# A change to a kernel

A Trainium2 kernel in Tile for eight cores. Each change is traced through the code before it is run; then its result is given, and at the end why.

## The inputs

From the reference program:

~~~python
kernel_name = 'mk_decoder_postln_d1_seqx_r4_85ff9e'
~~~

The reference program's inputs, by name, type and shape, before any split over the cores:

~~~text
x: bfloat16 [32, 128, 256]
ctx_1024: bfloat16 [32, 128, 256]
L0_attn_W_in: bfloat16 [1024, 256]
L0_attn_W_conv: bfloat16 [512, 1, 4]
L0_attn_b_conv: bfloat16 [512]
L0_attn_W_x: bfloat16 [32, 512]
L0_attn_W_dt: bfloat16 [512, 512]
L0_attn_b_dt: bfloat16 [512]
L0_attn_W_out: bfloat16 [256, 512]
L0_attn_A_log: bfloat16 [512, 16]
L0_attn_D: bfloat16 [512]
L0_xattn_w_q: bfloat16 [256, 256]
L0_xattn_b_q: bfloat16 [256]
L0_xattn_w_k: bfloat16 [256, 256]
L0_xattn_b_k: bfloat16 [256]
L0_xattn_w_v: bfloat16 [256, 256]
L0_xattn_b_v: bfloat16 [256]
L0_xattn_w_o: bfloat16 [256, 256]
L0_xattn_b_o: bfloat16 [256]
L0_ffn_w1: bfloat16 [1024, 256]
L0_ffn_b1: bfloat16 [1024]
L0_ffn_w2: bfloat16 [256, 1024]
L0_ffn_b2: bfloat16 [256]
~~~

## The kernel

This version passes the check below.

~~~python
import concourse.bass as bass
import concourse.tile as tile
from concourse import mybir
from concourse.replica_groups import PhysicalAddress, get_dma_mask_from_physical, logical_to_physical_core_id
BF = mybir.dt.bfloat16
FP16 = mybir.dt.float16
F32 = mybir.dt.float32
I32 = mybir.dt.int32
I8 = mybir.dt.int8
U8 = mybir.dt.uint8
AF = mybir.ActivationFunctionType
ALU = mybir.AluOpType
AX = mybir.AxisListType
ET = mybir.EngineType
GROUPS = [list(range(8))]
ATT_ORDER = '''
Yeh:2 A1a:0 A1a:1 A1b:0 A1c:0 V:0 A1d:0 Ypm:2 A1b:1 A1e:0 Ve:0 A1c:1 A1d:1 Yg:2 A1e:1 A1f:0
A1a:2 A1f:1 A2a:0 A1b:2 A1a:3 A2b:0 A1c:2 A1d:2 A2c:0 A1b:3 A1e:2 Bm:0:0 A1c:3 A2d:0 A1d:3 A1f:2
Bm:0:1 A1e:3 A2e:0 A2a:2 A2a:1 A1f:3 A2b:2 B:0:0 A2b:1 A2a:3 Br:0:0 A2c:1 B:0:1 A2d:1 Bm:1:0 A2e:1
A2c:2 Br:0:1 B:1:0 A2d:2 Br:1:0 A2b:3 C1a:0 Bm:1:1 B:1:1 A2e:2 Bm:2:0 Br:1:1 A2c:3 B:2:0 A2d:3 C1b:0
Bm:2:1 Br:2:0 B:2:1 C1a:1 V:2 Br:2:1 Cm:0:0 C2:0:0 Ve:2 V:3 E:0:0 C1b:1 Cm:0:1 C2:0:1 A2e:3 Bm:3:1
S:0:0 E:0:1 B:3:1 Ve:3 Bm:3:0 S:0:1 Br:3:1 B:3:0 C1a:2 Br:3:0 Cm:1:0 C2:1:0 D1a:0 E:1:0 C1b:2 Cm:1:1
C2:1:1 D1b:0 C1a:3 D1c:0 S:1:0 E:1:1 Cm:2:0 V:1 C1b:3 D2a:0 C2:2:0 Ve:1 Cm:2:1 S:1:1 C2:2:1 D2b:0
E:2:0 D2c:0 D1a:1 E:2:1 S:2:0 Cm:3:1 D1b:1 D1c:1 C2:3:1 D2d:0 S:2:1 D2a:1 Cm:3:0 E:3:1 D2e:0 D2h:0
D2f:0 C2:3:0 D2g:0 D2b:1 D1a:2 E:3:0 D2n:0 D1b:2 D1c:2 D2j:0 D2i:0 D1a:3 D2a:2 D2c:1 D1b:3 D2b:2
D1c:3 D2c:2 D2d:1 D2a:3 D2e:1 D2f:1 D2d:2 D2b:3 D2g:1 D2e:2 D2c:3 D2h:2 D2f:2 D2h:1 D2g:2 D2d:3
D2n:1 D2e:3 D2n:2 D2f:3 D2j:1 D2i:1 D2g:3 D2h:3 D2j:2 D2i:2 D2i:3 D2n:3 D2j:3
'''
def input_shard_spec():
    b = ("core_a", "core_b", "hbm")
    return {"x": (b, None, None), "ctx_1024": (b, None, None),
            "L0_ffn_w1": (b, None), "L0_ffn_w2": (b, None), "L0_ffn_b2": (b,)}
def kernel(tc, ins, outs):
    nc = tc.nc
    out = outs[0]
    pe, dve, act, pool, sp = nc.tensor, nc.vector, nc.scalar, nc.gpsimd, nc.sync
    with (
        tc.sbuf_pool(name="c", bufs=1) as C,
        tc.sbuf_pool(name="w", bufs=2) as W,
    ):
        manual = tc.manual_schedule(engines={ET.PE, ET.Activation, ET.DVE, ET.Pool})
        manual.__enter__()
        start_pool = tc.psum_pool(name="ps", bufs=8)
        PS = start_pool.__enter__()
        def misc0(shape, dt=F32):
            return PS.tile(shape, dt, name="s")
        xT = C.tile([128, 2, 2, 256], BF, name="xT")
        winT = C.tile([128, 2, 1024], BF, name="winT")
        wdtT = C.tile([128, 4, 512], BF, name="wdtT")
        wxT = C.tile([128, 4, 16], BF, name="wxT")
        woutT = C.tile([128, 4, 256], BF, name="woutT")
        ctxT = C.tile([128, 2, 512], BF, name="ctxT")
        x_sb = C.tile([128, 4, 256], BF, name="x_sb")
        wconv = C.tile([128, 4, 4], BF, name="wconv")
        alog = C.tile([128, 4, 16], BF, name="alog")
        vec0 = C.tile([4, 128], BF, name="vec0")
        vec = C.tile([16, 128], BF, name="vec")
        wq = C.tile([128, 2, 256], BF, name="wq")
        wk = C.tile([128, 2, 256], BF, name="wk")
        wv = C.tile([128, 2, 256], BF, name="wv")
        wo = C.tile([128, 2, 256], BF, name="wo")
        rows = C.tile([1, 4, 256], BF, name="rows")
        w1 = C.tile([128, 256], BF, name="w1")
        w2 = C.tile([32, 1024], BF, name="w2")
        b2bc = C.tile([128, 32], BF, name="b2bc")
        W_in = ins["L0_attn_W_in"]
        for u in range(2):
            act.dma_start(x_sb[u * 64:(u + 1) * 64], ins["x"][:, :, :].rearrange("b (k u) c -> u k b c", u=2)[u])
        act.dma_start(wconv[:], ins["L0_attn_W_conv"][:, :, :].rearrange("(o p) u k -> p o (u k)", p=128))
        act.dma_start(vec0[:], ins["L0_attn_b_conv"][:].rearrange("(o p) -> o p", p=128))
        act.dma_start(alog[:], ins["L0_attn_A_log"][:, :].rearrange("(o p) n -> p o n", p=128))
        for h in range(2):
            sp.dma_start_transpose(winT[:, :, h * 512:(h + 1) * 512], W_in[h * 512:(h + 1) * 512, :])
        sp.dma_start_transpose(wdtT[:, :, 0:256], ins["L0_attn_W_dt"][0:256, :])
        sp.dma_start_transpose(wdtT[:, :, 256:512], ins["L0_attn_W_dt"][256:512, :])
        sp.dma_start_transpose(wxT[:], ins["L0_attn_W_x"][16:32, :])
        for i, (n, k) in enumerate((("L0_attn_b_dt", 4), ("L0_attn_D", 4), ("L0_ffn_b1", 8))):
            sp.dma_start(vec[4 * i:4 * i + k, :], ins[n][:].rearrange("(o p) -> o p", p=128))
        sp.dma_start(w1[:], ins["L0_ffn_w1"][:, :])
        sp.dma_start(w2[:], ins["L0_ffn_w2"][:, :])
        sp.dma_start(b2bc[:], ins["L0_ffn_b2"][:].rearrange("(u c) -> u c", u=1).to_broadcast((128, 32)))
        sp.dma_start_transpose(ctxT[:], ins["ctx_1024"][:, :, :].rearrange("b t c -> (b t) c"))
        sp.dma_start_transpose(woutT[:], ins["L0_attn_W_out"][:, :])
        for t, n in ((wk, "w_k"), (wv, "w_v"), (wq, "w_q"), (wo, "w_o")):
            sp.dma_start(t[:], ins["L0_xattn_" + n][:, :].rearrange("(o p) c -> p o c", p=128))
        for i, n in enumerate(("b_q", "b_k", "b_v", "b_o")):
            sp.dma_start(rows[0:1, i, :], ins["L0_xattn_" + n][:].rearrange("(u c) -> u c", u=1))
        idf = C.tile([128, 128], F32, name="idf")
        idb = C.tile([128, 128], BF, name="idb")
        idk = C.tile([128, 64], BF, name="idk")
        onesf = C.tile([128, 128], F32, name="onesf")
        onesb = C.tile([1, 512], BF, name="onesb")
        zero = C.tile([128, 512], BF, name="zero")
        maskq = C.tile([128, 4, 128], BF, name="maskq")
        maskk = C.tile([128, 4, 128], BF, name="maskk")
        xpad = C.tile([128, 3, 2, 4, 66], BF, name="xpad")
        xnat = C.tile([128, 4, 132], BF, name="xnat")
        hhs = [C.tile([128, 1025], BF, name=f"hh{i}") for i in range(3)]
        dve.memset(zero[:], 0.0)
        pool.memset(onesf[:], 1.0)
        pool.affine_select(idb[:], onesf[:], pattern=[[1, 128]], compare_op=ALU.is_equal, fill=0.0, base=0, channel_multiplier=-1)
        pool.memset(xpad[:, :, :, :, 0:2], 0.0)
        pool.memset(xnat[:, :, 0:4], 0.0)
        for u in range(2):
            s = slice(u * 64, (u + 1) * 64)
            pool.tensor_copy(idk[s], idb[s, s])
        pool.affine_select(idf[:], onesf[:], pattern=[[1, 128]], compare_op=ALU.is_equal, fill=0.0, base=0, channel_multiplier=-1)
        for t in hhs:
            pool.memset(t[:, 0:1], 0.0)
        pool.memset(onesb[:], 1.0)
        neghalf = C.tile([128, 1], F32, name="neghalf")
        pool.memset(neghalf[:], -0.5)
        c1024 = C.tile([128, 1], F32, name="c1024")
        pool.memset(c1024[:], 1024.0)
        eps = C.tile([128, 1], F32, name="eps")
        pool.memset(eps[:], 1.0e-5)
        euler = C.tile([128, 16], F32, name="euler")
        pool.memset(euler[:], 2.718281828459045)
        tbl = C.tile([128, 1], F32, name="tbl")
        act.activation(tbl[:], zero[:, 0:1], AF.Silu)
        pw = misc0([128, 512])
        def warm(n):
            for _ in range(n):
                pe.matmul(pw[:], zero[:, 0:128], zero[:], start=True, stop=True)
        warm(7)
        xps = misc0([128, 2, 4, 128], BF)
        for c in range(2):
            for b in range(4):
                pe.transpose(xps[:, c, b, :], x_sb[:, b, c * 128:(c + 1) * 128], idb[:])
        xTv = xT[:].rearrange("p c u (b k) -> p c b u k", b=4)
        for c in range(2):
            src = xps[:, c].rearrange("p b (u k) -> p b u k", u=2)
            dve.tensor_copy(xTv[:, c], src)
        vecT = C.tile([128, 20], F32, name="vecT")
        wcf = C.tile([128, 4, 4], F32, name="wcf")
        dconv = C.tile([128, 3, 4, 128], BF, name="dconv")
        dve.tensor_copy(wcf[:], wconv[:])
        for k in range(4):
            dve.tensor_scalar(dconv[:, 0, k, :], idb[:], wcf[:, 0, k:k + 1], None, ALU.mult)
        for k in range(4):
            pool.tensor_scalar(dconv[:, 1, k, :], idb[:], wcf[:, 1, k:k + 1], 1.0, ALU.mult, ALU.mult)
        for k in range(4):
            pool.tensor_scalar(dconv[:, 2, k, :], idb[:], wcf[:, 2, k:k + 1], 1.0, ALU.mult, ALU.mult)
        Aneg = [C.tile([128, n], F32, name=f"Aneg{n}") for n in (16, 48)]
        pool.tensor_tensor(Aneg[0][:], euler[:], alog[:, 0, :], ALU.pow)
        pool.tensor_scalar(Aneg[0][:], Aneg[0][:], -1.0, 1.0, ALU.mult, ALU.mult)
        xs = C.tile([128, 4, 4, 2, 64], BF, name="xs")
        g = C.tile([128, 4, 512], BF, name="g")
        TAPS = (((1, 2), (0, 1), (1, 1), (0, 0)), ((0, 1), (1, 1), (0, 0), (1, 0)))
        def xin(d):
            ps = misc0([128, 512])
            for c in range(2):
                pe.matmul(ps[:], winT[:, c, d * 128:(d + 1) * 128], xT[:, c].rearrange("p u t -> p (u t)"), start=(c == 0), stop=(c == 1))
            if d < 3:
                (dve.tensor_copy if d == 2 else act.copy)(xpad[:, d, :, :, 2:66], ps[:].rearrange("p (u b k) -> p u b k", u=2, b=4))
            else:
                dve.tensor_copy(xnat[:, :, 4:132].rearrange("p b (k u) -> p u b k", u=2), ps[:].rearrange("p (u b k) -> p u b k", u=2, b=4))
        def conv(d):
            out_v = xs[:, d].rearrange("p b u k -> p u b k")
            if d < 3:
                ps = misc0([128, 512])
                for u in range(2):
                    for k, (s, sh) in enumerate(TAPS[u]):
                        pe.matmul(ps[:, u * 256:(u + 1) * 256], dconv[:, d, k, :], xpad[:, d, s, :, 2 - sh:66 - sh], start=(k == 0 and u == 0), stop=(k == 3 and u == 1))
                act.activation(out_v, ps[:].rearrange("p (u b k) -> p u b k", u=2, b=4), AF.Silu, bias=vecT[:, d:d + 1])
            else:
                acc = W.tile([128, 4, 128], F32, name="acc", bufs=1)
                dve.tensor_scalar(acc[:], xnat[:, :, 1:129], wcf[:, d, 0:1], None, ALU.mult)
                for k in range(1, 4):
                    dve.scalar_tensor_tensor(acc[:], xnat[:, :, 1 + k:129 + k], wcf[:, d, k:k + 1], acc[:], ALU.mult, ALU.add)
                return lambda: act.activation(out_v, acc[:].rearrange("p b (k u) -> p u b k", u=2), AF.Silu, bias=vecT[:, d:d + 1])
        def res(d):
            ps = misc0([128, 512])
            for c in range(2):
                pe.matmul(ps[:], winT[:, c, 512 + d * 128:640 + d * 128], xT[:, c].rearrange("p u t -> p (u t)"), start=(c == 0), stop=(c == 1))
            act.activation(g[:, d, :], ps[:], AF.Silu)
        def dtmm(ps, d, k):
            pe.matmul(ps.rearrange("p (u b k) -> p u b k", u=2, b=4), wdtT[:, k, d * 128:(d + 1) * 128], xs[:, k].rearrange("p b u k -> p u b k"), start=(k == 0), stop=(k == 3))
        wall = C.tile([128, 8, 644], BF, name="wall")
        w18 = C.tile([128, 256], I8, name="w18")
        w28 = C.tile([32, 1024], I8, name="w28")
        w1q = C.tile([128, 256], BF, name="w1q")
        w2q = C.tile([32, 1024], BF, name="w2q")
        w1s = C.tile([128, 2], F32, name="w1s")
        w2s = C.tile([32, 2], F32, name="w2s")
        dd = C.tile([32, 2, 32], F32, name="dd")
        pay = C.tile([128, 644], BF, name="pay")
        def ffn_scales():
            dve.tensor_reduce(w1s[:, 0:1], w1[:], AX.X, ALU.max, apply_absolute_value=True)
            dve.tensor_reduce(w2s[:, 0:1], w2[:], AX.X, ALU.max, apply_absolute_value=True)
            for s in (w1s, w2s):
                dve.tensor_scalar(s[:, 0:1], s[:, 0:1], 1.0e-8, 1.0 / 127.0, ALU.max, ALU.mult)
                dve.reciprocal(s[:, 1:2], s[:, 0:1])
            dve.tensor_copy(pay[:, 512:514].bitcast(F32), w1s[:, 0:1])
            for i in range(2):
                dve.tensor_scalar(dd[:, i, :], idf[0:32, 0:32], w2s[:, i:i + 1], None, ALU.mult)
        def ffn_quant(step):
            if step == 0:
                pool.tensor_scalar(w18[:], w1[:], w1s[:, 1:2], 1.0, ALU.mult, ALU.mult)
                pool.tensor_copy(w1q[:], w18[:])
            else:
                pool.tensor_scalar(w28[:], w2[:], w2s[:, 1:2], 1.0, ALU.mult, ALU.mult)
                pool.tensor_scalar(w2q[:], w28[:], w2s[:, 0:1], 1.0, ALU.mult, ALU.mult)
        for d in (0, 3, 1, 2):
            xin(d)
            if d == 0:
                psv = misc0([128, 20], BF)
                pe.transpose(psv[:, 0:4], vec0[:], idb[0:4, 0:4])
                dve.tensor_copy(vecT[:, 0:4], psv[:, 0:4])
        conv(0), conv(1)
        c3 = conv(3)
        ffn_scales()
        ffn_quant(0), ffn_quant(1)
        conv(2)
        res(0), res(1)
        c3()
        dtp = [misc0([128, 512])[:] for _ in range(2)]
        for k in range(2):
            dtmm(dtp[0], 0, k)
        res(2), res(3)
        for k in range(2, 4):
            dtmm(dtp[0], 0, k)
        pe.transpose(psv[:, 4:20], vec[:], idb[0:16, 0:16])
        dve.tensor_copy(vecT[:, 4:20], psv[:, 4:20])
        Bs = C.tile([128, 4, 4, 4], BF, name="Bs")
        diagB = C.tile([128, 4, 16, 64], BF, name="diagB", tag="bigB")
        bsum = C.tile([128, 4], F32, name="bsum")
        dsum = C.tile([64, 4, 64], BF, name="dsum")
        def mk_diag(eng, q):
            eng.tensor_tensor(diagB[:, q], idk[:].unsqueeze(1).to_broadcast((128, 16, 64)),
                              Bs[:, q].rearrange("p b n -> p (b n)").unsqueeze(2).to_broadcast((128, 16, 64)), ALU.mult)
        dtv = C.tile([128, 4, 3, 256], F32, name="dtv", tag="bigA")
        uu = C.tile([128, 4, 4, 2, 64], BF, name="uu")
        uT = C.tile([128, 4, 4, 128], BF, name="uT")
        for d in range(4):
            if d == 1:
                for k in range(4):
                    dtmm(dtp[1], 1, k)
            elif d > 1:
                dtp.append(misc0([128, 512])[:])
                for k in range(4):
                    dtmm(dtp[d], d, k)
            act.activation(dtv[:, d, 0:2, :].rearrange("p u t -> p (u t)"), dtp[d], AF.Softplus, bias=vecT[:, 4 + d:5 + d])
        ps = misc0([128, 4, 16])
        for b in range(4):
            for k in range(4):
                pe.matmul(ps[:, b, :], xs[:, k, b].rearrange("p u k -> p (u k)"), wxT[:, k, :], start=(k == 0), stop=(k == 3))
        dve.tensor_copy(Bs[:].rearrange("p g b n -> p b g n"), ps[:].rearrange("p b (g n) -> p b g n", g=4))
        mk_diag(pool, 0)
        for q in range(1, 4):
            mk_diag(pool, q)
        def u_mul(d):
            dve.tensor_tensor(uu[:, d].rearrange("p b u k -> p u b k"), dtv[:, d, 0:2, :].rearrange("p u (b k) -> p u b k", b=4), xs[:, d].rearrange("p b u k -> p u b k"), ALU.mult)
            dve.tensor_tensor(dtv[:, d, 2, :], dtv[:, d, 0, :], dtv[:, d, 1, :], ALU.add)
            dve.memset(dtv[:, d].rearrange("p s (b k) -> p s b k", b=4)[:, 0:3:2, :, 0:1], 1.0e30)
        def u_transpose(d, ps):
            for b in range(4):
                pe.transpose(ps[:, b, :], uu[:, d, b].rearrange("p u k -> p (u k)"), idb[:])
        u_mul(0)
        ps = misc0([128, 4, 128], BF)
        u_transpose(0, ps)
        dve.tensor_copy(uT[:, 0], ps[:])
        dve.tensor_reduce(bsum[:], Bs[:].rearrange("p g b n -> p b g n"), AX.XY, ALU.add)
        dve.tensor_tensor(dsum[:], idk[0:64].unsqueeze(1).to_broadcast((64, 4, 64)),
                          bsum[0:64].unsqueeze(2).to_broadcast((64, 4, 64)), ALU.mult)
        warm(6)
        for d in range(1, 4):
            u_mul(d)
        dD = C.tile([128, 4, 128], BF, name="dD")
        for d in range(4):
            pool.tensor_scalar(dD[:, d, :], idb[:], vecT[:, 8 + d:9 + d], 1.0, ALU.mult, ALU.mult)
        wps = {}
        def ffn_weights(step):
            if step == 0:
                wps[0] = ps = scan_misc([128, 512], BF)
                for c in range(2):
                    pe.transpose(ps[:, c * 128:(c + 1) * 128], w1q[:, c * 128:(c + 1) * 128], idb[:])
                for f in range(8):
                    pe.transpose(ps[:, 256 + f * 32:288 + f * 32], w2q[:, f * 128:(f + 1) * 128], idb[0:32, 0:32])
            elif step == 1:
                dve.tensor_copy(pay[:, 0:512], wps[0][:])
                wps[1] = ps = scan_misc([128, 2, 32])
                pe.matmul(ps[:].rearrange("p i c -> p (i c)"), onesf[0:32, :], dd[:].rearrange("p i c -> p (i c)"), start=True, stop=True)
            else:
                ps = wps[1]
                dve.tensor_copy(pay[:, 514:578].bitcast(F32), ps[:, 0, :])
                dve.tensor_tensor(pay[:, 578:642].bitcast(F32), ps[:, 1, :], b2bc[:], ALU.mult)
                with tc.collective(replica_groups=GROUPS, shared_outs=[wall[:]], sems=1) as cc:
                    (recv,) = cc.sems
                    inc = cc.remote_dma_broadcast_einops(wall[:], pay[:], remote_sem=recv, repeat="R p f -> S p R f")
                    cc.wait_inc(recv, inc, acquire=[wall[:]])
        pool.memset(pay[:, 642:644], 0.0)
        wqp = C.tile([128, 2, 16, 32], BF, name="wqp")
        wkp = C.tile([128, 2, 16, 32], BF, name="wkp")
        bqp = C.tile([1, 16, 32], BF, name="bqp")
        bkp = C.tile([1, 16, 32], BF, name="bkp")
        va = C.tile([128, 4, 16, 17], BF, name="va")
        kT = C.tile([128, 4, 512], BF, name="kT")
        msel = [C.tile([128, 4, 4, 32], BF, name=f"msel{i}") for i in range(2)]
        def pool_prep(step):
            hd = lambda t: t.rearrange("p (h e) -> p h e", h=16)
            if step == 0:
                for t in (wkp, bkp, bqp):
                    pool.memset(t[:], 0.0)
            elif step == 1:
                pool.memset(wqp[:], 0.0)
                pool.tensor_copy(bkp[:, :, 0:16], hd(rows[:, 1, :]))
                pool.memset(bkp[:, :, 16:17], -1.0)
            elif step == 2:
                for c in range(2):
                    pool.tensor_copy(wkp[:, c, :, 0:16], hd(wk[:, c, :]))
            elif step == 3:
                for c in range(2):
                    pool.tensor_scalar(wqp[:, c, :, 0:16], hd(wq[:, c, :]), 0.25, 1.0, ALU.mult, ALU.mult)
                pool.tensor_scalar(bqp[:, :, 0:16], hd(rows[:, 0, :]), 0.25, 1.0, ALU.mult, ALU.mult)
            elif step == 4:
                pool.memset(va[:], 1.0)
            elif step in (6, 9):
                pool.memset(msel[step // 9][:], 0.0)
            elif step == 10:
                zv = zero[:].rearrange("p (g u k) -> p g u k", g=4, u=2)
                pool.affine_select(maskk[:].rearrange("p g (u k) -> p g u k", u=2), zv, pattern=[[0, 4], [1, 2], [2, 64]], compare_op=ALU.is_ge, fill=-1.0e9, base=0, channel_multiplier=-1)
            elif step == 5:
                pool.memset(sel0[:], 0.0)
                pool.memset(sel0[0:1, :], 1.0)
                pool.memset(borow[:], 0.0)
            elif step in (7, 8):
                u = step - 7
                q = slice(u * 64, u * 64 + 64)
                z = zero[:].rearrange("p (g t) -> p g t", g=4)
                pool.affine_select(maskq[q], z[q], pattern=[[0, 4], [-1, 128]], compare_op=ALU.is_ge, fill=-1.0e9, base=u, channel_multiplier=2)
        def scan_misc(shape, dt=F32):
            return PM.tile(shape, dt, name="pk", bufs=1)
        kps = {}
        bcol = C.tile([128, 10], F32, name="bcol")
        bvc = C.tile([128, 2], BF, name="bvc")
        sel0 = C.tile([128, 128], BF, name="sel0")
        borow = C.tile([128, 256], BF, name="borow")
        bps = {}
        def bias_prep(step):
            if step == 0:
                bps[0] = ps = scan_misc([128, 10])
                for i, t in enumerate((bqp, bkp)):
                    for gr in range(4):
                        pe.matmul(ps[:, 4 * i + gr:4 * i + gr + 1], t[:, gr * 4:gr * 4 + 4, :].rearrange("p h e -> p (h e)"), onesb[:, 0:1], start=True, stop=True)
                for c in range(2):
                    pe.matmul(ps[:, 8 + c:9 + c], rows[:, 2, c * 128:(c + 1) * 128], onesb[:, 0:1], start=True, stop=True)
            elif step == 1:
                dve.tensor_copy(bcol[:], bps[0][:])
                dve.tensor_copy(bvc[:], bcol[:, 8:10])
                bps[1] = ps = scan_misc([1, 256])
                for c in range(2):
                    pe.matmul(ps[:], bvc[:, c:c + 1], wo[:, c, :], start=(c == 0), stop=False)
                pe.matmul(ps[:], onesb[:, 0:1], rows[:, 3, :], start=False, stop=True)
            else:
                dve.tensor_copy(borow[0:1, :], bps[1][:])
        def kmm(gr, tag):
            kps[gr] = ps = PM.tile([128, 512], F32, name=tag, bufs=2 if tag == "pa" else 1)
            for c in range(2):
                pe.matmul(ps[:], wkp[:, c, gr * 4:gr * 4 + 4, :].rearrange("p h e -> p (h e)"), ctxT[:, c, :], start=(c == 0), stop=(c == 1))
        def kev(gr):
            act.activation(kT[:, gr, :], kps[gr][:], AF.Identity, bias=bcol[:, 4 + gr:5 + gr])
        def vals(b):
            ps = misc([128, 256])
            for c in range(2):
                pe.matmul(ps[:], ctxT[:, c, b * 128:(b + 1) * 128], wv[:, c, :], start=(c == 0), stop=(c == 1))
            act.copy(va[:, b, :, 0:16], ps[:].rearrange("p (h e) -> p h e", h=16))
        yg = C.tile([128, 4, 4, 2, 64], BF, name="yg")
        N = 16
        dA, b0p, b1p, ehs, yps = {}, {}, {}, {}, {}
        def exps(i):
            d, q = divmod(i, 4)
            dA[i] = W.tile([128, 3, 4, 4, 64], BF, name="dA", bufs=4)
            for n in range(4):
                col = (d * 16 + q * 4 + n) if d == 0 else ((d - 1) * 16 + q * 4 + n)
                act.activation(dA[i][:, :, :, n, :], dtv[:, d].rearrange("p s (b k) -> p s b k", b=4), AF.Exp, scale=Aneg[min(d, 1)][:, col:col + 1])
        def bmm(i, u):
            d, q = divmod(i, 4)
            if u:
                b1p[i] = big()
                if i in (2, 3):
                    for _ in range(2):
                        pe.matmul(b1p[i][:, 0, :], zero[:, 0:128], zero[:], start=True, stop=True)
            else:
                b0p[i] = [PM.tile([128, 512], F32, name="pa") for _ in range(2)]
                if i >= 13:
                    for t in b0p[i][:1]:
                        pe.matmul(t[:], zero[:, 0:128], zero[:], start=True, stop=True)
            for b in range(4):
                o = slice((b % 2) * 256, (b % 2) * 256 + 256)
                dst = b1p[i][:, b // 2, o] if u else b0p[i][b // 2][:, o]
                s = slice(u * 64, u * 64 + 64)
                pe.matmul(dst, uT[s, d, b, :], diagB[s, q, b * 4:(b + 1) * 4, :].rearrange("p n k -> p (n k)"), start=(b % 2 == 0), stop=(u == 0 and b % 2 == 1))
        def ab(i):
            t = W.tile([128, 2, 512], BF, name="ab")
            for h in range(2):
                dve.tensor_tensor(t[:, h, :], dA[i][:, 1, 2 * h:2 * h + 2].rearrange("p b n k -> p (b n k)"), b0p[i][h][:], ALU.mult)
                pe.matmul(b1p[i][:, h, :], idb[:], t[:, h, :], start=False, stop=True)
        def scan(i):
            dve.tensor_tensor_scan(hhs[i % 3][:, 1:1025], dA[i][:, 2].rearrange("p b n k -> p (b n k)"),
                                   b1p[i][:].rearrange("p i f -> p (i f)"), 0.0, ALU.mult, ALU.add)
            ehs[i] = W.tile([128, 4, 4, 64], BF, name="eh")
            w = 4 if i < N - 2 else 2
            for b in range(0, 4, w):
                pool.tensor_tensor(ehs[i][:, b:b + w].rearrange("p b n k -> p (b n k)"), dA[i][:, 0, b:b + w].rearrange("p b n k -> p (b n k)"),
                                   hhs[i % 3][:, b * 256:(b + w) * 256], ALU.mult)
        def ysum(i):
            d, q = divmod(i, 4)
            if q == 0:
                halves = ((0, 4, "py"),) if d < 3 else ((0, 2, "py"), (2, 4, "pk"))
                yps[d] = [(slice(lo, hi), PM.tile([128, 2, hi - lo, 64], F32, name=name, bufs=1)) for lo, hi, name in halves]
            for k in range(len(yps[d])):
                ysum_part(i, k)
        def ysum_part(i, part):
            d, q = divmod(i, 4)
            bs, ps = yps[d][part]
            if q == 0:
                pe.matmul(ps[:], dD[:, d, :], xs[:, d, bs].rearrange("p b u k -> p u b k"), start=True, stop=False)
                for b in range(bs.start, bs.stop):
                    pe.matmul(ps[:, 0, b - bs.start, :], uT[0:64, d, b, :], dsum[:, b, :], start=False, stop=False)
            hv = hhs[i % 3][:, 1:1025].rearrange("p (b n k) -> p b n k", b=4, n=4)
            for n in range(4):
                pe.matmul(ps[:, 1], idb[:], hv[:, bs, n, :], start=False, stop=False)
            for n in range(4):
                pe.matmul(ps[:, 0], idb[:], ehs[i][:, bs, n, :], start=False, stop=(q == 3 and n == 3))
        def gate(d, part):
            bs, ps = yps[d][part]
            dve.tensor_tensor(yg[:, d, bs].rearrange("p b u k -> p u b k"), ps[:], g[:, d].rearrange("p (u b k) -> p u b k", u=2, b=4)[:, :, bs], ALU.mult)
        def last_scan(b):
            i, o = N - 1, b * 256
            dve.tensor_tensor_scan(hhs[i % 3][:, 1 + o:513 + o], dA[i][:, 2, b:b + 2].rearrange("p b n k -> p (b n k)"),
                                   b1p[i][:, b // 2, :], 0.0, ALU.mult, ALU.add)
        def last_even(b):
            i, o = N - 1, b * 256
            if b == 0:
                ehs[i] = W.tile([128, 4, 4, 64], BF, name="eh")
            dve.tensor_tensor(ehs[i][:, b:b + 2].rearrange("p b n k -> p (b n k)"), dA[i][:, 0, b:b + 2].rearrange("p b n k -> p (b n k)"), hhs[i % 3][:, o:o + 512], ALU.mult)
        def last_sum(b):
            ysum_part(N - 1, b // 2)
        def last_gate(b):
            gate(3, b // 2)
        start_pool.__exit__(None, None, None)
        main_pool = tc.psum_pool(name="pm", bufs=2)
        PM = main_pool.__enter__()
        def big():
            return PM.tile([128, 2, 512], F32, name="pb")
        ups = {}
        pw = PM.tile([128, 512], F32, name="pk", bufs=1)
        exps(0)
        bmm(0, 0), bmm(0, 1)
        warm(15)
        ups[1] = PM.tile([128, 2, 4, 128], BF, name="py", bufs=1)
        for d in (1, 2):
            u_transpose(d, ups[1][:, d - 1])
        ab(0)
        dve.tensor_copy(uT[:, 1:3], ups[1][:])
        exps(1)
        bmm(1, 0)
        warm(4)
        for i in range(N + 1):
            if i + 2 < N:
                exps(i + 2)
            if i == 0:
                act.activation(Aneg[1][:], alog[:, 1:4, :].rearrange("p a b -> p (a b)"), AF.Exp)
            if i + 1 < N:
                bmm(i + 1, 1)
            if i == 0:
                ups[3] = PM.tile([128, 4, 128], BF, name="py", bufs=1)
                u_transpose(3, ups[3])
                warm(2)
                scan(0)
            if i + 1 < N:
                ab(i + 1)
            if i == 0:
                dve.tensor_copy(uT[:, 3], ups[3][:])
            if i == 1:
                dve.tensor_scalar(Aneg[1][:], Aneg[1][:], -1.0, None, ALU.mult)
            if i in (5, 9, 13):
                gate(i // 4 - 1, 0)
            if 0 < i < N - 1:
                scan(i)
            pool_prep(i)
            if i + 2 < N:
                bmm(i + 2, 0)
            if 1 <= i < N - 1:
                ysum(i - 1)
            elif i == N - 1:
                ysum_part(i - 1, 0)
            if 4 <= i <= 6:
                bias_prep(i - 4)
            if i == 6:
                kmm(0, "pk")
            elif i == 8:
                kev(0)
                kmm(1, "pk")
            elif i == 10:
                kev(1)
            if 10 <= i <= 12:
                ffn_weights(i - 10)
            if i == 14:
                for gr in (2, 3):
                    kmm(gr, "pa")
                    kev(gr)
        last_scan(0), last_even(0), last_sum(0)
        ysum_part(N - 2, 1)
        last_scan(2), last_gate(0)
        banks = [0]
        def misc(shape, dt=F32):
            banks[0] += 1
            name, bufs = (("pk", 1), ("pa", 2), ("py", 1), ("pa", 2))[banks[0] % 4]
            return PM.tile(shape, dt, name=name, bufs=bufs)
        x1 = C.tile([128, 4, 256], BF, name="x1")
        x2 = C.tile([128, 4, 256], F32, name="x2")
        x2T = C.tile([128, 2, 4, 128], F32, name="x2T")
        cmb = C.tile([128, 4], F32, name="cmb")
        T = {}
        def small(b, name, shape, dt=F32, bufs=4):
            T[b, name] = W.tile(shape, dt, name=name, bufs=bufs)
            return T[b, name][:]
        KF = lambda b, j, gr: kT[32 * j:32 * j + 32, gr, b * 128:(b + 1) * 128]
        pend = [0]
        def X(n):
            pend[0] += n
        def warm_tile(ap):
            for _ in range(pend[0]):
                pe.matmul(ap, zero[:, 0:128], zero[:, 0:ap.shape[-1]], start=True, stop=True)
            pend[0] = 0
        def A1a(b):
            T[b, "w"] = ps = misc([128, 256])
            warm_tile(ps[:])
            pe.matmul(ps[:], idb[:], x_sb[:, b, :], start=True, stop=False)
            for k in range(4):
                pe.matmul(ps[:], yg[:, k, b].rearrange("p u k -> p (u k)"), woutT[:, k, :], start=False, stop=(k == 3))
        def stats(b, src, n):
            dve.bn_stats(small(b, "st" + n, [128, 6]), T[b, src][:])
        def aggr(b, n):
            dve.bn_aggr(small(b, "mv" + n, [128, 2]), T[b, "st" + n][:])
        def addeps(b, n):
            dve.tensor_scalar(small(b, "ve" + n, [128, 1]), T[b, "mv" + n][:, 1:2], 1.0e-5, None, ALU.add)
        def rstd(b, n):
            pool.tensor_tensor(small(b, "rs" + n, [128, 1]), T[b, "ve" + n][:], neghalf[:], ALU.pow)
        def A1b(b): stats(b, "w", "1")
        def A1c(b): aggr(b, "1")
        def A1d(b): addeps(b, "1")
        def A1e(b): rstd(b, "1")
        def A1f(b):
            dve.tensor_scalar(x1[:, b, :], T[b, "w"][:], T[b, "mv1"][:, 0:1], T[b, "rs1"][:], ALU.subtract, ALU.mult)
        def A2a(b):
            T[b, "t"] = ps = misc([128, 2, 128], BF)
            for c in range(2):
                pe.transpose(ps[:, c, :], x1[:, b, c * 128:(c + 1) * 128], idb[:])
        def A2b(b):
            act.copy(small(b, "x1T", [128, 2, 128], BF), T[b, "t"][:])
        def A2c(b):
            T[b, "qp"] = ps = misc([128, 4, 128])
            warm_tile(ps[:].rearrange("p a b -> p (a b)"))
            for gr in range(4):
                for c in range(2):
                    pe.matmul(ps[:, gr, :], wqp[:, c, gr * 4:gr * 4 + 4, :].rearrange("p h e -> p (h e)"), T[b, "x1T"][:, c, :], start=(c == 0), stop=(c == 1))
        def A2d(b):
            q = small(b, "qT", [128, 4, 128], BF)
            for gr in range(2):
                act.activation(q[:, gr, :], T[b, "qp"][:, gr, :], AF.Identity, bias=bcol[:, gr:gr + 1])
        def A2e(b):
            for gr in range(2, 4):
                dve.tensor_scalar(T[b, "qT"][:, gr, :], T[b, "qp"][:, gr, :], bcol[:, gr:gr + 1], None, ALU.add)
        def V(b):
            T[b, "v"] = ps = misc([128, 256])
            warm_tile(ps[:])
            for c in range(2):
                pe.matmul(ps[:], ctxT[:, c, b * 128:(b + 1) * 128], wv[:, c, :], start=(c == 0), stop=(c == 1))
        def Ve(b):
            act.copy(va[:, b, :, 0:16], T[b, "v"][:].rearrange("p (h e) -> p h e", h=16))
        def Bm(b, jj):
            T[b, jj, "s"] = s = big()
            warm_tile(s[:, 0, :])
            for j2 in range(2):
                pe.matmul(s[:, j2, :], idb[:], maskq[:].rearrange("p a b -> p (a b)"), start=True, stop=False)
        def B(b, jj):
            for gr in range(4):
                for j2 in range(2):
                    j = jj * 2 + j2
                    pe.matmul(T[b, jj, "s"][:, j2, gr * 128:(gr + 1) * 128], T[b, "qT"][32 * j:32 * j + 32, gr, :], KF(b, j, gr), start=False, stop=(gr == 3))
        def Br(b, jj):
            dve.tensor_reduce(msel[b % 2][:].rearrange("p g j e -> p j g e")[:, jj * 2:jj * 2 + 2, :, 16:17],
                              T[b, jj, "s"][:].rearrange("p j (g k) -> p j g k", g=4), AX.X, ALU.max)
        def C1a(b):
            T[b, "c"] = ps = misc([128, 4, 128], BF)
            for gr in range(4):
                pe.transpose(ps[:, gr, :], msel[b % 2][:, gr].rearrange("p j e -> p (j e)"), idb[:])
        def C1b(b):
            dve.tensor_tensor(small(b, "qT2", [128, 4, 128], BF), T[b, "qT"][:], T[b, "c"][:], ALU.add)
        def Cm(b, jj):
            T[b, jj, "e"] = s = big()
            if b == 3:
                for j2 in range(2):
                    pe.matmul(s[:, j2, :], idb[:], maskk[:].rearrange("p a b -> p (a b)"), start=True, stop=False)
        def C2(b, jj):
            warm_tile(T[b, jj, "e"][:, 0, :])
            for gr in range(4):
                for j2 in range(2):
                    j = jj * 2 + j2
                    pe.matmul(T[b, jj, "e"][:, j2, gr * 128:(gr + 1) * 128], KF(b, j, gr), T[b, "qT2"][32 * j:32 * j + 32, gr, :], start=(gr == 0 and b < 3), stop=(gr == 3))
        def E(b, jj):
            if (b, "pT") not in T:
                T[b, "pT"] = W.tile([128, 4, 4, 128], BF, name="pT", tag="dA", bufs=4)
            act.activation(T[b, "pT"][:, jj * 2:jj * 2 + 2].rearrange("p j g q -> p (j g q)"), T[b, jj, "e"][:].rearrange("p j f -> p (j f)"), AF.Exp)
        def S(b, jj):
            pv = T[b, "pT"][:, jj * 2:jj * 2 + 2].rearrange("p j g (u k) -> p (j g) u k", u=2)
            pool.affine_select(pv, pv, pattern=[[0, 8], [1, 2], [2, 64]], compare_op=ALU.is_ge, fill=0.0, base=0, channel_multiplier=-1)
        def D1a(b):
            T[b, "o"] = ps = misc([128, 16, 17])
            for h in range(16):
                pe.matmul(ps[:, h, :], T[b, "pT"][:, h % 4, h // 4, :], va[:, b, h, :], start=True, stop=True)
        def D1b(b):
            dve.reciprocal(small(b, "rec", [128, 16, 1]), T[b, "o"][:, :, 16:17])
        def D1c(b):
            dve.tensor_tensor(small(b, "on", [128, 16, 16], BF), T[b, "o"][:, :, 0:16], T[b, "rec"][:].to_broadcast((128, 16, 16)), ALU.mult)
        def D2a(b):
            T[b, "u"] = ps = misc([128, 2, 128], BF)
            for c in range(2):
                pe.transpose(ps[:, c, :], T[b, "on"][:].rearrange("p h e -> p (h e)")[:, c * 128:(c + 1) * 128], idb[:])
        def D2b(b):
            act.copy(small(b, "oT", [128, 2, 128], BF), T[b, "u"][:])
        def D2c(b):
            T[b, "r"] = ps = misc([128, 256])
            warm_tile(ps[:])
            pe.matmul(ps[:], idb[:], x1[:, b, :], start=True, stop=False)
            pe.matmul(ps[:], sel0[:], borow[:], start=False, stop=False)
            for c in range(2):
                pe.matmul(ps[:], T[b, "oT"][:, c, :], wo[:, c, :], start=False, stop=(c == 1))
        def D2d(b): stats(b, "r", "2")
        def D2e(b): aggr(b, "2")
        def D2f(b): addeps(b, "2")
        def D2g(b): rstd(b, "2")
        def D2h(b):
            dve.tensor_reduce(small(b, "pm", [128, 1]), T[b, "r"][:], AX.X, ALU.max)
        def D2i(b):
            dve.tensor_scalar(cmb[:, b:b + 1], T[b, "pm"][:], T[b, "mv2"][:, 0:1], T[b, "rs2"][:], ALU.subtract, ALU.mult)
        def D2n(b):
            pool.tensor_scalar(small(b, "nm", [128, 1]), T[b, "mv2"][:, 0:1], T[b, "rs2"][:], -1.0, ALU.mult, ALU.mult)
        def D2j(b):
            act.activation(x2[:, b, :], T[b, "r"][:], AF.Identity, scale=T[b, "rs2"][:], bias=T[b, "nm"][:])
        def Ta(b):
            T[b, "x"] = ps = misc([128, 2, 128])
            for c in range(2):
                pe.transpose(ps[:, c, :], x2[:, b, c * 128:(c + 1) * 128], idf[:])
        def Tb(b):
            act.activation(x2T[:, :, b, :], T[b, "x"][:], AF.Relu)
        PIECES = dict(X=X, Yeh=last_even, Ypm=last_sum, Yg=last_gate, A1a=A1a, A1b=A1b, A1c=A1c, A1d=A1d, A1e=A1e, A1f=A1f, A2a=A2a, A2b=A2b, A2c=A2c, A2d=A2d, A2e=A2e,
                      V=V, Ve=Ve, Bm=Bm, B=B, Br=Br, C1a=C1a, C1b=C1b, Cm=Cm, C2=C2, E=E, S=S, D1a=D1a, D1b=D1b, D1c=D1c,
                      D2a=D2a, D2b=D2b, D2c=D2c, D2d=D2d, D2e=D2e, D2f=D2f, D2g=D2g, D2h=D2h, D2i=D2i, D2n=D2n, D2j=D2j, Ta=Ta, Tb=Tb)
        for piece in ATT_ORDER.split():
            name, *args = piece.split(":")
            PIECES[name](*map(int, args))
        fps = {}
        side = [big() for _ in range(2)]
        pw2 = side[0][:, 0, :]
        def warm2(n):
            for _ in range(n):
                pe.matmul(pw2, zero[:, 0:128], zero[:], start=True, stop=True)
        def send_max(cm, tag):
            tp = side[1][:, 0, 0:128]
            pe.matmul(tp, cm.to_broadcast((128, 128)), idf[:], start=True, stop=True)
            mine = C.tile([128, 1], F32, name="mine" + tag)
            every = C.tile([128, 8, 1], F32, name="every" + tag)
            dve.tensor_reduce(mine[:], tp, AX.X, ALU.max)
            with tc.collective(replica_groups=GROUPS, shared_outs=[every[:]], sems=1) as cc:
                (recv,) = cc.sems
                inc = cc.remote_dma_broadcast_einops(every[:], mine[:], remote_sem=recv, repeat="R p f -> S p R f")
                cc.wait_inc(recv, inc, acquire=[every[:]])
            return every
        def scale_of(every, tag):
            r = C.tile([128, 2], F32, name="res" + tag)
            gm = C.tile([128, 1], F32, name="gm" + tag)
            dve.tensor_reduce(gm[:], every[:].rearrange("p r u -> p (r u)"), AX.X, ALU.max)
            dve.tensor_scalar(r[:, 0:1], gm[:], 1.0e-8, 1.0 / 255.0, ALU.max, ALU.mult)
            dve.reciprocal(r[:, 1:2], r[:, 0:1])
            return r
        w1sc = wall[:, :, 512:514].bitcast(F32)
        iw1 = C.tile([128, 8], F32, name="iw1")
        b1w = C.tile([128, 8], F32, name="b1w")
        cm1 = C.tile([128, 1], F32, name="cm1")
        q16 = C.tile([128, 2, 512], FP16, name="q16")
        q1T = C.tile([128, 2, 512], BF, name="q1T")
        sc1 = C.tile([128, 8, 1], F32, name="sc1")
        bi1 = C.tile([128, 8], I32, name="bi1")
        bf1 = C.tile([128, 8], F32, name="bf1")
        bs1 = C.tile([128, 8], F32, name="bs1")
        dve.tensor_reduce(cm1[:], cmb[:], AX.X, ALU.max)
        warm2(4)
        ev1 = send_max(cm1[:], "a")
        for b in range(4):
            ps = misc([128, 2, 128])
            for c in range(2):
                pe.transpose(ps[:, c, :], x2[:, b, c * 128:(c + 1) * 128], idf[:])
            act.activation(x2T[:, :, b, :], ps[:], AF.Relu)
        warm2(6)
        dve.reciprocal(iw1[:].unsqueeze(2), w1sc)
        dve.tensor_tensor(b1w[:], vecT[:, 12:20], iw1[:], ALU.mult)
        s1 = scale_of(ev1, "a")
        x2f = x2T[:].rearrange("p c b t -> p c (b t)")
        act.activation(q16[:, 0, 0:256], x2f[:, 0, 0:256], AF.Identity, scale=s1[:, 1:2], bias=c1024[:])
        dve.tensor_scalar(q16[:, 0, 256:512], x2f[:, 0, 256:512], s1[:, 1:2], 1024.0, ALU.mult, ALU.add)
        act.activation(q16[:, 1, 0:256], x2f[:, 1, 0:256], AF.Identity, scale=s1[:, 1:2], bias=c1024[:])
        dve.tensor_scalar(q1T[:, 0], q16[:, 0], 1279.0, -1024.0, ALU.min, ALU.add)
        dve.tensor_scalar(q16[:, 1, 256:512], x2f[:, 1, 256:512], s1[:, 1:2], 1024.0, ALU.mult, ALU.add)
        dve.tensor_scalar(q1T[:, 1], q16[:, 1], 1279.0, -1024.0, ALU.min, ALU.add)
        pool.tensor_scalar(bi1[:], b1w[:], s1[:, 1:2], 1.0, ALU.mult, ALU.mult)
        pool.tensor_scalar(sc1[:], w1sc, s1[:, 0:1], 1.0, ALU.mult, ALU.mult)
        pool.tensor_copy(bf1[:], bi1[:])
        pool.tensor_tensor(bs1[:].unsqueeze(2), bf1[:].unsqueeze(2), sc1[:], ALU.mult)
        h = C.tile([128, 8, 512], F32, name="h", tag="bigA")
        hm = C.tile([128, 8], F32, name="hm")
        hmr = C.tile([128, 8], F32, name="hmr")
        order = tuple(range(8))
        def f1mm(f, c):
            if f not in fps:
                fps[f] = misc([128, 512])
            pe.matmul(fps[f][:], wall[:, f, c * 128:(c + 1) * 128], q1T[:, c], start=(c == 0), stop=(c == 1))
        for i, f in enumerate(order):
            if i == 0:
                for g4 in order[:4]:
                    f1mm(g4, 0)
            if i >= 4:
                f1mm(f, 0)
            f1mm(f, 1)
            dve.tensor_reduce(hm[:, f:f + 1], fps[f][:], AX.X, ALU.max)
            act.activation(h[:, f, :], fps[f][:], AF.Relu, bias=bs1[:, f:f + 1], scale=sc1[:, f])
        act.activation(tbl[:], zero[:, 0:1], AF.Sqrt)
        dve.tensor_tensor(hm[:], hm[:], bf1[:], ALU.add)
        dve.tensor_tensor(hmr[:].unsqueeze(2), hm[:].unsqueeze(2), sc1[:], ALU.mult)
        cm2 = C.tile([128, 1], F32, name="cm2")
        dve.tensor_reduce(cm2[:], hmr[:], AX.X, ALU.max)
        ev2 = send_max(cm2[:], "b")
        warm2(8)
        s2 = scale_of(ev2, "b")
        sw2 = wall[:, :, 514:578].bitcast(F32)
        bi2 = C.tile([128, 8, 32], I32, name="bi2")
        bs2 = C.tile([128, 8, 32], F32, name="bs2")
        h16 = C.tile([128, 8, 512], FP16, name="h16")
        hq = C.tile([128, 8, 512], BF, name="hq", tag="bigB")
        bk = lambda b: slice(b * 128, (b + 1) * 128)
        def quant(eng, b, lo, hi):
            src, dst = h[:, lo:hi, bk(b)], h16[:, lo:hi, bk(b)]
            if eng is act:
                act.activation(dst, src, AF.Identity, scale=s2[:, 1:2], bias=c1024[:])
            else:
                eng.tensor_scalar(dst, src, s2[:, 1:2], 1024.0, ALU.mult, ALU.add)
        def clip(b):
            dve.tensor_scalar(hq[:, :, bk(b)], h16[:, :, bk(b)], 1279.0, -1024.0, ALU.min, ALU.add)
        ops2 = [misc([128, 256]) for b in range(4)]
        def f2mm(b):
            for f in range(8):
                pe.matmul(ops2[b][:], hq[:, f, bk(b)], wall[:, :, 256 + f * 32:288 + f * 32], start=(f == 0), stop=False)
            pe.matmul(ops2[b][:], idf[:], bs2[:].rearrange("p r c -> p (r c)"), start=False, stop=True)
        every = [W.tile([128, 8, 256], BF, name="every", tag="dA", bufs=4)[:] for b in range(4)]
        ot = [C.tile([128, 256], BF, name=f"ot{b}")[:] for b in range(4)]
        gather = tc.collective(replica_groups=GROUPS, shared_outs=every, sems=4)
        cc = gather.__enter__()
        pool.tensor_scalar(bi2[:], wall[:, :, 578:642].bitcast(F32), s2[:, 1:2], 1.0, ALU.mult, ALU.mult)
        pool.tensor_copy(bs2[:], bi2[:])
        pool.tensor_tensor(bs2[:], bs2[:], sw2, ALU.mult)
        ln = {}
        def ln3(b, step):
            if step == "z":
                ln[b] = [W.tile([128, k], F32, name=n, bufs=4) for n, k in (("z", 256), ("st", 6), ("mv3", 2), ("sd", 1), ("rs3", 2))]
            z, st, mv, sd, rs = ln[b]
            if step == "z":
                dve.scalar_tensor_tensor(z[:], ops2[b][:], s2[:, 0:1], x2[:, b], ALU.mult, ALU.add)
            elif step == "s":
                dve.bn_stats(st[:], z[:])
            elif step == "a":
                dve.bn_aggr(mv[:], st[:])
                act.activation(sd[:], mv[:, 1:2], AF.Sqrt, bias=eps[:])
            else:
                dve.reciprocal(rs[:, 0:1], sd[:])
                dve.tensor_scalar(rs[:, 1:2], mv[:, 0:1], rs[:, 0:1], -1.0, ALU.mult, ALU.mult)
                act.activation(ot[b], z[:], AF.Identity, scale=rs[:, 0:1], bias=rs[:, 1:2])
        for b in range(4):
            quant(act, b, 0, 4 if b < 2 else 6)
        for piece in "q0 p0 q1 p1 z0 q2 s0 a0 p2 r0 q3 z1 p3 s1 a1 z2 r1 s2 a2 z3 r2 s3 a3 r3".split():
            step, b = piece[0], int(piece[1])
            if step == "q":
                quant(dve, b, 4 if b < 2 else 6, 8)
            elif step == "p":
                clip(b)
                f2mm(b)
            else:
                ln3(b, step)
        ov = out[:, :, :].rearrange("(r b) (k u) c -> b u k r c", r=8, u=2)
        split = lambda ap: ap.rearrange("(u k) ... -> u k ...", u=2)
        for arm in tc.SwitchCoreId([ET.Pool, ET.SP], n=128):
            rank = arm.logical % 8
            chip = arm.logical - rank
            phys = [logical_to_physical_core_id(chip + r, arm.node_id_4) for r in range(8)]
            masks = [get_dma_mask_from_physical(p, phys[0]) for p in phys]
            to = PhysicalAddress.from_phys(phys[0], node_id=arm.node_id_4)
            for b in range(4):
                if b or rank:
                    cc.remote_dma(every[b][:, rank, :], ot[b], remote_sem=cc.sems[b], pid=to.pnc, routing_id=to.rid, dma_engine_mask=masks[rank])
            if rank == 0:
                for b in range(4):
                    cc.wait_inc(cc.sems[b], sum(bin(m).count("1") for m in masks[0 if b else 1:]), acquire=[every[b]])
                halves = [slice(u * 64, u * 64 + 64) for u in range(2)]
                for u in range(2):
                    sp.dma_start(ov[0, u, :, 0], ot[0][halves[u]])
                for b in range(4):
                    r = slice(0 if b else 1, 8)
                    for u in range(2):
                        sp.dma_start(ov[b, u, :, r], every[b][halves[u], r])
        gather.__exit__(None, None, None)
        manual.__exit__(None, None, None)
        main_pool.__exit__(None, None, None)
~~~

## The check

Each version is built for the chip and then run in the instruction-level simulator with its race detector on. The run must end, and the outputs must be finite and agree with the reference within bounds. A version can fail by a data race, a semaphore race, a deadlock, NaN or inf, wrong values, a read of memory that it has not written, or a refusal by the build. The simulator fills memory that was never written with NaN and refuses most reads of bytes that still belong to an earlier tile. Tile gives a tile its slot at its first write; tiles of one tag take their slots in the order in which the code first writes them, while other ready work may be reordered; a deadlock over slots is found when the kernel is built.

## Change 1, to the kernel above

~~~diff
--- before.py
+++ after.py
@@ -241,6 +241,15 @@
                 for k in range(4):
                     dtmm(dtp[d], d, k)
             act.activation(dtv[:, d, 0:2, :].rearrange("p u t -> p (u t)"), dtp[d], AF.Softplus, bias=vecT[:, 4 + d:5 + d])
+        act.activation(tbl[:], zero[:, 0:1], AF.Exp)
+        def u_mul(d):
+            dve.tensor_tensor(dtv[:, d, 2, :], dtv[:, d, 0, :], dtv[:, d, 1, :], ALU.add)
+            dve.memset(dtv[:, d].rearrange("p s (b k) -> p s b k", b=4)[:, 0:3:2, :, 0:1], 1.0e30)
+            dve.tensor_tensor(uu[:, d].rearrange("p b u k -> p u b k"), dtv[:, d, 0:2, :].rearrange("p u (b k) -> p u b k", b=4), xs[:, d].rearrange("p b u k -> p u b k"), ALU.mult)
+        def u_transpose(d, ps):
+            for b in range(4):
+                pe.transpose(ps[:, b, :], uu[:, d, b].rearrange("p u k -> p (u k)"), idb[:])
+        u_mul(0)
         ps = misc0([128, 4, 16])
         for b in range(4):
             for k in range(4):
@@ -249,14 +258,6 @@
         mk_diag(pool, 0)
         for q in range(1, 4):
             mk_diag(pool, q)
-        def u_mul(d):
-            dve.tensor_tensor(uu[:, d].rearrange("p b u k -> p u b k"), dtv[:, d, 0:2, :].rearrange("p u (b k) -> p u b k", b=4), xs[:, d].rearrange("p b u k -> p u b k"), ALU.mult)
-            dve.tensor_tensor(dtv[:, d, 2, :], dtv[:, d, 0, :], dtv[:, d, 1, :], ALU.add)
-            dve.memset(dtv[:, d].rearrange("p s (b k) -> p s b k", b=4)[:, 0:3:2, :, 0:1], 1.0e30)
-        def u_transpose(d, ps):
-            for b in range(4):
-                pe.transpose(ps[:, b, :], uu[:, d, b].rearrange("p u k -> p (u k)"), idb[:])
-        u_mul(0)
         ps = misc0([128, 4, 128], BF)
         u_transpose(0, ps)
         dve.tensor_copy(uT[:, 0], ps[:])
~~~

### Trace

1. Hunk one, after the Softplus loop: adds `act.activation(tbl[:], zero[:, 0:1], AF.Exp)`, touching `tbl` and the activation table. It defines `u_mul`, now ordered add, memset, multiply, and an unchanged `u_transpose`, and calls `u_mul(0)` ahead of the `ps = misc0([128, 4, 16])` block. Buffers: `dtv`, `uu`, `xs`. Hunk two: removes the old definitions and call, in which the multiply into `uu` stood first, then the add, then the memset.

2. Added Exp. `tbl` is [128, 1] F32, `zero` is BF and is filled by `dve.memset(zero[:], 0.0)` near the start. The earlier write of `tbl` is the Silu on the same engine, and the next is the Sqrt far below; nothing reads `tbl`. Operands are SBUF on ScalarE, so they are legal. The next real ScalarE work is `exps(0)`, which uses Exp as well. The effect is an earlier table load.

3. Does the moved call create a cycle on DVE? `u_mul(0)` needs the Softplus for d=0, which needs `dtp[0]` (four matmuls) and `vecT[:, 4:5]`, copied by DVE before the loop. The Bs copy now stands behind `u_mul(0)` on DVE. The Softplus instructions do not read `Bs` or `diagB`, so none of them waits on that copy. The `misc0` tiles are allocated and written in the same order as before: `dtp[2]`, `dtp[3]`, the [128, 4, 16] tile, the BF transpose tile. A cycle through the "s" slots is not formed.

4. Name check. `ps` inside `u_transpose` is a parameter, so the two successive outer `ps` do not mix. `uu`, `dtv`, `xs` and `idb` exist before the new position. `u_mul(d)` for d=1..3 still runs after `warm(6)`, with the new body.

5. Order inside `u_mul`. First `dtv[:, d, 2, :] = dtv[:, d, 0, :] + dtv[:, d, 1, :]`; the true sum is kept. Then `dve.memset(... [:, 0:3:2, :, 0:1], 1.0e30)`: the slice 0:3:2 selects s=0 and s=2, all four b, k=0. Then the multiply reads `dtv[:, d, 0:2, :]`, i.e. s=0 and s=1. Question: does it now read the sentinel? For s=0, b=0, k=0 the element is column 0 of plane 0, which the memset wrote just before. The same holds for b=1..3 (columns 64, 128, 192). A dependency on the same tile orders the memset before the read, so this is a certain read of 1.0e30, not a race. Before the change the multiply came first and read the Softplus value.

6. First trip d=0: `uu[:, 0, b, 0, 0] = 1e30 * xs[:, 0, b, 0, 0]`. BF16 has fp32's exponent range, so this remains finite for an ordinary xs. Middle d=2 and last d=3 are the same. The sentinel in `dA` is meant to give exp(-large)=0 as a reset; those planes hold the same values as before, so `exps` is unaffected.

7. Follow `uu`. `u_transpose` moves it to `uT`, still finite. `bmm(i, 0)` multiplies by `diagB`, giving about 1e30·xs·B at k=0 in `b0p`. `ab` scales by `dA[i][:, 1]` and adds into `b1p`; `scan` places it in `hhs` at k=0, and decays it along k. `ysum_part` also adds `uT[0:64] * dsum` into the even plane directly, undamped. `gate` multiplies by `g` into `yg`, of order 1e28 to 1e30 for ordinary activations.

8. `A1a` sums `yg` times `woutT` over 512 channels into fp32 PSUM: finite, far above 1e20 for the first token of each batch. `A1b` then runs `bn_stats` on that row. The variance needs squares near 1e56, above the fp32 limit of 3.4e38. The variance overflows to inf, or to NaN if formed as a difference. `aggr` and `addeps` carry it; `rstd` raises inf to -0.5, giving 0 if the variance was inf. So a finite but wrong `x1` row could follow, while the inf itself lies in `mv1` and `ve1`.

9. Remaining place: the Bs copy and `mk_diag` are unchanged in content, and `bsum`/`dsum` read `Bs` after it on DVE. No unwritten read appears there.

10. Weighing: the only fault found is the sentinel placed before its plane is read, and it is certain on every schedule. Its first visible form is expected to be an overflow to inf in the first layer-norm variance, ahead of the output comparison. Should the overflow be absorbed by the zero reciprocal root, finite wrong values would remain as the second possibility.

Verdict before the run: it produces NaN or inf (chance of passing: 2 in 100).

### Result

The version produced NaN or inf.

~~~text
concourse.bass_interp.WorkerFailure: Worker process crashed during simulation: 3 (exit code 1), 4 (exit code 1), 5 (exit code 1), 6 (exit code 1), 7 (exit code 1), 8 (exit code 1)
Worker 3 raised bass_rust.NonfiniteError: st1_1137 has 256 nonfinite elements, 33.33333333333333%
(The other workers' errors are in this exception's `raised`, and on stderr.)
~~~

## Trying a fix

Steps 5 and 8 found this fault: the memset of 1.0e30 precedes the multiply that reads plane 0. The message's `st1_1137` is a tile named "st1", written by `bn_stats` in `A1b`; its 256 nonfinite elements of 128 x 6 = 768 are the stated 33.33%, two of six statistics per partition.

~~~diff
--- before.py
+++ after.py
@@ -245,6 +245,6 @@
         def u_mul(d):
             dve.tensor_tensor(dtv[:, d, 2, :], dtv[:, d, 0, :], dtv[:, d, 1, :], ALU.add)
+            dve.tensor_tensor(uu[:, d].rearrange("p b u k -> p u b k"), dtv[:, d, 0:2, :].rearrange("p u (b k) -> p u b k", b=4), xs[:, d].rearrange("p b u k -> p u b k"), ALU.mult)
             dve.memset(dtv[:, d].rearrange("p s (b k) -> p s b k", b=4)[:, 0:3:2, :, 0:1], 1.0e30)
-            dve.tensor_tensor(uu[:, d].rearrange("p b u k -> p u b k"), dtv[:, d, 0:2, :].rearrange("p u (b k) -> p u b k", b=4), xs[:, d].rearrange("p b u k -> p u b k"), ALU.mult)
         def u_transpose(d, ps):
             for b in range(4):
~~~

Both the sum and the multiply now read the Softplus values, and the sentinel is stored last, before `exps` reads it. The early Exp and the moved `u_mul(0)` stay. No tile, semaphore or PSUM slot is added, and no Softplus waits on `Bs`, so the DVE order forms no cycle. The remaining risk is a fault hidden behind the overflow, for which the code shows no sign. Chance of passing: 96 in 100.

The patched version passed the check.

The run confirms that storing the sentinel after both reads cures the fault; the patched version was not run on a chip. One definition serves all four d, so no other place needs mending. The early Exp and the moved `u_mul(0)` stay; only the new statement order is given up, and no order is added. "two of six statistics per partition" is likely rather than proven: the message gives a total, not positions.

## Why change 1 failed

The deciding rule comes from the code: a value must be read before its sentinel overwrites it. Before the change the multiply into `uu` stood ahead of the memset, and that statement order alone protected plane 0. The dependencies follow the order in which the code writes the statements; they cannot restore a value already overwritten.

On a chip the harm would be the same (not run there): the dependency makes the multiply read the sentinel, and the data is wrong whatever the checker says.

The trace in hindsight. Step 5 decided it, and step 7 followed the value to `yg`.

Step 8 is false in "for the first token of each batch. `A1b` then runs `bn_stats` on that row": a row of `st1` has six elements, so 256 nonfinite ones need at least 43 rows. The scan carries h forward from k=0, which likely spreads the value to the later tokens. The step is also incomplete in "the inf itself lies in `mv1` and `ve1`": the message finds nonfinite values already in `st1`, the direct output of `bn_stats`, from which `aggr` would have carried them on.

The magnitude "1e28 to 1e30" in step 7 was a guess. The run stops at `st1`, so the branch of steps 8 and 10 with finite wrong values is not reached. The patched version keeps the Exp and the earlier call and passes, which agrees with steps 2 to 4; it does not measure when the table is loaded.

To carry over. When statements inside a helper are reordered, check each in-place overwrite, such as a sentinel memset, against every later read of those elements, with the slice indices written out.
